# Pairwise bilinear interactions of 32 embedding fields feeding a three-layer tower

A Trainium2 kernel in raw Bass, and a series of changes to it. Each change is traced through the code, then its result is given.

The kernel runs four batch tiles of 512 rows; the first tile is written out and the other three form a loop on each engine. GpSimd gathers embedding rows, PE transposes them, ACT and DVE split each field into a high and a low part in `halves`, and the sync queue copies those into the six-slot ring `mov`. PE multiplies 248 chunks of pair weights by `mov` in 124 units, DVE multiplies each unit by the partner field into `prod`, PE sums the products with `sel` into `z_ps`, and a three-layer tower follows one tile later. In the first tile ACT and DVE split 30 raw weight groups into `w_ring` and the sync queue stores them to `w_split`, from which later tiles reload them. Each engine but GpSimd walks a list of events ("W", "T", "S" and others), and counted semaphores order the engines against one another.

## The inputs

The reference program's inputs, by name, type and shape:

~~~text
dense_ctx: float32 [2048, 16]
ids: int32 [2048, 32]
tbl_0: float32 [1250, 64]
tbl_1: float32 [1250, 64]
tbl_2: float32 [1250, 64]
tbl_3: float32 [1250, 64]
tbl_4: float32 [125000, 64]
tbl_5: float32 [125000, 64]
tbl_6: float32 [125000, 64]
tbl_7: float32 [1250, 64]
tbl_8: float32 [1250, 64]
tbl_9: float32 [1250, 64]
tbl_10: float32 [12500, 64]
tbl_11: float32 [1250, 64]
tbl_12: float32 [12500, 64]
tbl_13: float32 [1000, 64]
tbl_14: float32 [1000, 64]
tbl_15: float32 [1000, 64]
tbl_16: float32 [12500, 64]
tbl_17: float32 [1250, 64]
tbl_18: float32 [1250, 64]
tbl_19: float32 [1250, 64]
tbl_20: float32 [12500, 64]
tbl_21: float32 [12500, 64]
tbl_22: float32 [1250, 64]
tbl_23: float32 [1000, 64]
tbl_24: float32 [1000, 64]
tbl_25: float32 [1250, 64]
tbl_26: float32 [1000, 64]
tbl_27: float32 [1250, 64]
tbl_28: float32 [12500, 64]
tbl_29: float32 [1000, 64]
tbl_30: float32 [1000, 64]
tbl_31: float32 [1000, 64]
W_top1: float32 [512, 512]
b_top1: float32 [512]
W_top2: float32 [512, 256]
b_top2: float32 [256]
W_top3: float32 [256, 1]
L0_rec_w: float32 [496, 64, 64]
~~~

## The kernel

This version passes the check below.

~~~python
from contextlib import ExitStack
import concourse.bass as bass
import numpy as np
from concourse import mybir
FIELDS, EMBED, BATCH, DENSE = 32, 64, 2048, 16
H1, H2 = 512, 256
P = 128
TB = 512
TILES = BATCH // TB
BLOCKS = TB // P
TWINS = FIELDS // 2
def pair_row(i, j):
    return i * (2 * FIELDS - i - 1) // 2 + j - i - 1
def chunk_order():
    chunks = []
    for i in range(FIELDS - 2, -1, -1):
        chunks += [("twin", i, m) for m in range(i // 2 + 1, TWINS)]
        if i % 4 == 0:
            chunks.append(("odd", i, i // 4))
    return chunks
CHUNKS = chunk_order()
STEP = 4
STEPS = len(CHUNKS) // STEP
UNITS = len(CHUNKS) // 2
SLOTS = 32 // 2
ZBANKS = 4
TWIN_CHUNKS = [c for c in CHUNKS if c[0] == "twin"]
ODD = FIELDS // 4
LAG = 2
WG = 8
WGROUPS = len(TWIN_CHUNKS) // WG
WCOLS = WG * P
MLP = H1 // P + H2 // P + 1
def chunk_pairs(chunk):
    kind, i, m = chunk
    if kind == "twin":
        return [(i, 2 * m), (i, 2 * m + 1)]
    return [(4 * m, 4 * m + 1), (4 * m + 2, 4 * m + 3)]
def z_row(c, half):
    bank, step, group = c // (STEP * SLOTS), c % (STEP * SLOTS) // STEP, c % STEP
    return bank * P + 32 * group + 2 * step + half
def dense_row(d):
    return (ZBANKS - 1) * P + 32 * (d // 4) + 28 + d % 4
def tile_schedule():
    group_end = {}
    seen = 0
    for c, chunk in enumerate(CHUNKS):
        if chunk[0] == "twin":
            seen += 1
            if seen % WG == 0:
                group_end[seen // WG - 1] = c // STEP
    ev = [("W", 0), ("W", 1), ("W", 2), ("T", 0), ("R",), ("Z", ZBANKS - 1), ("T", 1), ("M", 0),
          ("T", 2), ("M", 1)]
    next_t, next_m = 3, 2
    for t in range(STEPS):
        lowest = min(i for _, i, _ in CHUNKS[STEP * t:STEP * t + STEP])
        while next_t < TWINS and lowest <= (35 if next_t <= 6 else 33) - 2 * next_t:
            ev.append(("T", next_t))
            next_t += 1
        ev.append(("S", t))
        ev += [("W", g + 3) for g in range(WGROUPS - 3) if group_end[g] == t]
        if next_m < MLP:
            ev.append(("M", next_m))
            next_m += 1
        if t == MLP:
            ev.append(("D",))
        if t >= SLOTS and (t - LAG) % SLOTS == SLOTS - 1:
            ev.append(("Z", t // SLOTS - 1))
    return ev
SCHEDULE = tile_schedule()
GATHER_RING, MOV_RING, W_RING, RAW_RING, PROD_RING = 8, 6, 4, 3, 6
CHUNK_OF_ODD = {m: c for c, (kind, _, m) in enumerate(CHUNKS) if kind == "odd"}
TWIN_INDEX = {c: n for n, c in enumerate(c for c, x in enumerate(CHUNKS) if x[0] == "twin")}
def last_unit_of_source(i):
    mine = [c for c, (kind, a, m) in enumerate(CHUNKS) if a == i or (kind == "odd" and i == 4 * m + 2)]
    return max(mine) // 2
def last_unit_of_group(g):
    return max(c for c, n in TWIN_INDEX.items() if n // WG == g) // 2
def mov_slot(i):
    return (FIELDS - 2 - i) % MOV_RING
def mov_uses(i):
    slot = mov_slot(i)
    per = len(range(slot, FIELDS - 1, MOV_RING))
    return per, (FIELDS - 2 - i) // MOV_RING + 1
def w_uses(g):
    return len(range(g % W_RING, WGROUPS, W_RING)), g // W_RING + 1
def tower_kernel(nc, ids, tables, dense, w_twin, w_odd, w1, b1, w2, b2, w3, out):
    fp32, f32r, i32 = mybir.dt.float32, mybir.dt.float32r, mybir.dt.int32
    ALU, ACT = mybir.AluOpType, mybir.ActivationFunctionType
    w_split = nc.dram_tensor("w_split", (WGROUPS, P, WCOLS), fp32, kind="Internal").ap()
    with ExitStack() as ctx:
        def sb(name, shape, dt=fp32):
            return ctx.enter_context(nc.sbuf_tensor(name, shape, dt))
        def ps(name, shape):
            return ctx.enter_context(nc.psum_tensor(name, shape, fp32))
        def sem(name):
            return ctx.enter_context(nc.semaphore(name))
        ids_sb = sb("ids_sb", [P, BLOCKS * FIELDS], i32)
        rows = sb("rows", [P, GATHER_RING, BLOCKS, P])
        vT = sb("vT", [P, TWINS, TB])
        v_odd = sb("v_odd", [P, 2, TB])
        halves = sb("halves", [P, 2, 2, TB], f32r)
        mov = sb("mov", [P, MOV_RING, 2, TB], f32r)
        w_raw = sb("w_raw", [P, RAW_RING, WCOLS])
        w_ring = sb("w_ring", [P, W_RING, WCOLS], f32r)
        w_odd_raw = sb("w_odd_raw", [P, ODD, 2, EMBED])
        w_odd_sb = sb("w_odd_sb", [P, ODD, 3, EMBED], f32r)
        prod = sb("prod", [P, PROD_RING, 2, TB])
        sel = sb("sel", [P, SLOTS, 32])
        ident = sb("ident", [P, P])
        z_sb = sb("z_sb", [P, ZBANKS, TB])
        h1_sb = sb("h1_sb", [P, H1 // P, TB])
        h2_sb = sb("h2_sb", [P, H2 // P, TB])
        y_sb = sb("y_sb", [1, TB])
        w1_sb = sb("w1_sb", [P, ZBANKS, H1])
        w2_sb = sb("w2_sb", [P, H1 // P, H2])
        w3_sb = sb("w3_sb", [P, H2 // P])
        b1_sb = sb("b1_sb", [P, H1 // P])
        b2_sb = sb("b2_sb", [P, H2 // P])
        proj = [ps(f"proj{n}", [P, 2, TB]) for n in range(2)]
        z_ps = [ps(f"z_ps{n}", [P, TB]) for n in range(2)]
        turn_ps = ps("turn_ps", [P, TB])
        mlp_ps = ps("mlp_ps", [P, TB])
        s_passed = sem("waits_passed")
        s_ids = sem("ids_loaded")
        s_rows = [sem(f"rows_gathered{n}") for n in range(GATHER_RING)]
        s_ident = sem("ident_made")
        s_sel = sem("sel_made")
        s_par = sem("parameters_loaded")
        s_oraw = sem("w_odd_loaded")
        s_ohi = sem("w_odd_hi")
        s_olo = sem("w_odd_split")
        s_raw = [sem(f"w_raw_loaded{n}") for n in range(RAW_RING)]
        s_whi = sem("w_hi")
        s_wsp = sem("w_split_done")
        s_scr = [sem(f"w_stored{n}") for n in range(W_RING)]
        s_w = [sem(f"w_loaded{n}") for n in range(W_RING)]
        s_turn = sem("turned")
        s_vt = sem("vt_written")
        s_hi = sem("e_hi")
        s_lo = sem("e_lo")
        s_mov = [sem(f"mov_loaded{n}") for n in range(MOV_RING)]
        s_vodd = [sem(f"v_odd_loaded{n}") for n in range(2)]
        s_proj = sem("projected")
        s_prod = sem("multiplied")
        s_red = sem("reduced")
        s_z = sem("z_copied")
        s_dense = sem("dense_loaded")
        s_tower = sem("tower_summed")
        s_act = sem("tower_activated")
        s_out = sem("out_stored")
        block = ctx.enter_context(nc.Block())
        def wait(eng, s, tile, per_tile, count):
            value = tile * per_tile + count
            if not isinstance(tile, int) or value > 0:
                eng.wait_ge(s, value)
            if not isinstance(tile, int) and eng in alone:
                eng.sem_inc(s_passed, 1)
        alone = []
        def over_tiles(eng, body):
            body(0)
            with eng.Fori(1, TILES) as tile:
                body(tile)
        @block.gpsimd
        def _(pool):
            alone.append(pool)
            pool.memset(ident[:, :], 0.0).then_inc(s_ident, 1)
            pool.wait_ge(s_ident, 1)
            pool.affine_select(out=ident[:, :], in_=ident[:, :], compare_op=ALU.not_equal, fill=1.0,
                               base=0, pattern=[[-1, P]], channel_multiplier=1).then_inc(s_ident, 1)
            def body(tile):
                for n in range(GATHER_RING):
                    wait(pool, s_rows[n], tile, 2 * 128, 0)
                pool.dma_start(ids_sb[:, :], ids[tile, :, :]).then_inc(s_ids, 16)
                wait(pool, s_ids, tile, 16, 16)
                for k in range(TWINS):
                    wait(pool, s_turn, tile, TWINS, k - GATHER_RING + 1)
                    for blk in range(BLOCKS):
                        for half in range(2):
                            field = 2 * (TWINS - 1 - k) + half
                            at = blk * FIELDS + field
                            pool.indirect_dma_start(
                                rows[:, k % GATHER_RING, blk, half * EMBED:(half + 1) * EMBED], None,
                                tables[field],
                                bass.IndirectOffsetOnAxis(ap=ids_sb[:, at:at + 1], axis=0),
                            ).then_inc(s_rows[k % GATHER_RING], 16)
            over_tiles(pool, body)
        @block.sync
        def _(sp):
            alone.append(sp)
            def load_raw(g):
                if g >= RAW_RING:
                    sp.wait_ge(s_wsp, g - RAW_RING + 1)
                for half in range(2):
                    sp.dma_start(w_raw[half * EMBED:(half + 1) * EMBED, g % RAW_RING, :],
                                 w_twin[g, :, :]).then_inc(s_raw[g % RAW_RING], 16)
            def store_split(g):
                sp.wait_ge(s_wsp, g + 1)
                sp.dma_start(w_split[g, :, :], w_ring[:, g % W_RING, :].bitcast(fp32)).then_inc(s_scr[g % W_RING], 16)
            def weights(tile, g):
                if isinstance(tile, int):
                    for n in ([0, 1] if g == 0 else [g + 1]):
                        if n < WGROUPS:
                            load_raw(n)
                    if g:
                        store_split(g - 1)
                    return
                before = g - W_RING if g >= W_RING else max(range(g % W_RING, WGROUPS, W_RING))
                wait(sp, s_proj, tile, UNITS, last_unit_of_group(before) + 1 - (UNITS if g < W_RING else 0))
                sp.wait_ge(s_scr[g % W_RING], 16 * w_uses(g)[1])
                sp.dma_start(w_ring[:, g % W_RING, :].bitcast(fp32), w_split[g, :, :]).then_inc(s_w[g % W_RING], 16)
            def sources(tile, k):
                m = TWINS - 1 - k
                wait(sp, s_lo, tile, TWINS, k + 1)
                for i in (2 * m + 1, 2 * m):
                    if i == FIELDS - 1:
                        continue
                    before = i + MOV_RING
                    if before <= FIELDS - 2:
                        wait(sp, s_proj, tile, UNITS, last_unit_of_source(before) + 1)
                    else:
                        before = min(x for x in range(FIELDS - 1) if mov_slot(x) == mov_slot(i))
                        wait(sp, s_proj, tile, UNITS, last_unit_of_source(before) + 1 - UNITS)
                    src = halves[(i % 2) * EMBED:(i % 2 + 1) * EMBED, k % 2, :, :].bitcast(fp32)
                    for half in range(2):
                        sp.dma_start(mov[half * EMBED:(half + 1) * EMBED, mov_slot(i), :, :].bitcast(fp32),
                                     src).then_inc(s_mov[mov_slot(i)], 16)
                if m % 2 == 0:
                    g = m // 2
                    wait(sp, s_vt, tile, TWINS, k + 1)
                    if g + 2 < ODD:
                        wait(sp, s_prod, tile, UNITS, CHUNK_OF_ODD[g + 2] // 2 + 1)
                    else:
                        wait(sp, s_prod, tile, UNITS, CHUNK_OF_ODD[g % 2] // 2 + 1 - UNITS)
                    for half in range(2):
                        sp.dma_start(v_odd[half * EMBED:(half + 1) * EMBED, g % 2, :],
                                     vT[EMBED:P, m + half, :]).then_inc(s_vodd[g % 2], 16)
            def dense_rows(tile):
                wait(sp, s_tower, tile, MLP, H1 // P - MLP)
                for q in range(4):
                    sp.dma_start(z_sb[32 * q + 28:32 * q + 32, ZBANKS - 1, :],
                                 dense[tile, 4 * q:4 * q + 4, :]).then_inc(s_dense, 16)
            def result(tile):
                wait(sp, s_act, tile, MLP, 1)
                sp.dma_start(out[tile - 1, :, :], y_sb[:, :]).then_inc(s_out, 16)
            def body(tile):
                first = isinstance(tile, int)
                for ev in SCHEDULE:
                    if ev[0] == "W":
                        weights(tile, ev[1])
                    elif ev[0] == "T":
                        sources(tile, ev[1])
                    elif ev[0] == "D":
                        dense_rows(tile)
                    elif ev == ("M", MLP - 1) and not first:
                        result(tile)
                if first:
                    store_split(WGROUPS - 1)
            over_tiles(sp, body)
            result(TILES)
            sp.wait_ge(s_out, 16 * TILES + 16)
        @block.scalar
        def _(act):
            for half in range(2):
                act.dma_start(w_odd_raw[half * EMBED:(half + 1) * EMBED, :, :, :], w_odd).then_inc(s_oraw, 16)
            act.dma_start(w1_sb[:, :, :], w1).then_inc(s_par, 16)
            act.dma_start(w2_sb[:, :, :], w2).then_inc(s_par, 16)
            act.dma_start(w3_sb[:, :], w3).then_inc(s_par, 16)
            act.dma_start(b1_sb[:, :], b1).then_inc(s_par, 16)
            act.dma_start(b2_sb[:, :], b2).then_inc(s_par, 16)
            act.sem_inc(s_act, 1)
            act.sem_inc(s_out, 16)
            act.wait_ge(s_oraw, 32)
            act.wait_ge(s_ohi, 1)
            act.activation(w_odd_sb[:, :, 0:3:2, :], w_odd_raw[:, :, :, :], ACT.Copy).then_inc(s_ohi, 1)
            act.wait_ge(s_par, 80)
            def weights_hi(g):
                act.wait_ge(s_raw[g % RAW_RING], 32 * (g // RAW_RING + 1))
                if g >= W_RING:
                    act.wait_ge(s_proj, last_unit_of_group(g - W_RING) + 1)
                    act.wait_ge(s_scr[g % W_RING], 16 * (g // W_RING))
                act.activation(w_ring[:, g % W_RING, :], w_raw[:, g % RAW_RING, :], ACT.Copy).then_inc(s_whi, 1)
            def turned(tile, k):
                m = TWINS - 1 - k
                wait(act, s_turn, tile, TWINS, k + 1)
                if k == 0:
                    wait(act, s_prod, tile, UNITS, 0)
                act.activation(vT[:, m, :], turn_ps[:, :], ACT.Copy).then_inc(s_vt, 1)
                before = m + 2 if k >= 2 else 1 - k
                for i in (2 * before, 2 * before + 1):
                    if i < FIELDS - 1:
                        per, use = mov_uses(i)
                        wait(act, s_mov[mov_slot(i)], tile, 32 * per, 32 * (use if k >= 2 else use - per))
                act.activation(halves[:, k % 2, 0, :], turn_ps[:, :], ACT.Copy).then_inc(s_hi, 1)
            def tower(tile, n, banks):
                mlp_ps = banks[n % len(banks)]
                wait(act, s_tower, tile, MLP, n + 1 - MLP)
                if n < H1 // P:
                    act.activation(h1_sb[:, n, :], mlp_ps[:, :], ACT.Relu,
                                   bias=b1_sb[:, n:n + 1]).then_inc(s_act, 1)
                elif n < MLP - 1:
                    c = n - H1 // P
                    act.activation(h2_sb[:, c, :], mlp_ps[:, :], ACT.Relu,
                                   bias=b2_sb[:, c:c + 1]).then_inc(s_act, 1)
                else:
                    wait(act, s_out, tile, 16, 0)
                    act.activation(y_sb[:, :], mlp_ps[0:1, :], ACT.Copy).then_inc(s_act, 1)
            def z_copy(tile, G):
                wait(act, s_red, tile, STEPS, SLOTS * (G + 1) if G < ZBANKS - 1 else 0)
                if G < ZBANKS - 1:
                    act.activation(z_sb[:, G, :], z_ps[G % 2][:, :], ACT.Copy).then_inc(s_z, 1)
                    return
                for q in range(4):
                    part = slice(32 * q, 32 * q + 28)
                    last = act.activation(z_sb[part, G, :], z_ps[G % 2][part, :], ACT.Copy)
                last.then_inc(s_z, 1)
            def body(tile):
                first = isinstance(tile, int)
                for ev in SCHEDULE:
                    if ev[0] == "W" and first:
                        weights_hi(ev[1])
                    elif ev[0] == "T":
                        turned(tile, ev[1])
                    elif ev[0] == "M" and not first:
                        tower(tile, ev[1], [mlp_ps])
                    elif ev[0] == "Z" and not (first and ev[1] == ZBANKS - 1):
                        z_copy(tile, ev[1])
            over_tiles(act, body)
            z_copy(TILES, ZBANKS - 1)
            for n in range(MLP):
                tower(TILES, n, [mlp_ps, turn_ps])
        @block.vector
        def _(dve):
            dve.memset(w_odd_sb[:, :, :, :].bitcast(fp32), 0.0).then_inc(s_ohi, 1)
            dve.memset(sel[:, :, :], 0.0).then_inc(s_sel, 1)
            dve.wait_ge(s_sel, 1)
            flat = sel[:, :, :].rearrange("p s c -> p (s c)")
            for half in range(2):
                last = 34 * (SLOTS - 1) + half
                dve.memset(flat[half * EMBED:(half + 1) * EMBED, half:last + 1:34], 1.0).then_inc(s_sel, 1)
            dve.wait_ge(s_ohi, 2)
            dve.tensor_tensor(w_odd_sb[EMBED:P, :, 0:3:2, :], w_odd_raw[EMBED:P, :, :, :],
                              w_odd_sb[EMBED:P, :, 0:3:2, :].bitcast(fp32), ALU.subtract).then_inc(s_olo, 1)
            def weights_lo(g):
                dve.wait_ge(s_whi, g + 1)
                dve.tensor_tensor(w_ring[EMBED:P, g % W_RING, :], w_raw[EMBED:P, g % RAW_RING, :],
                                  w_ring[EMBED:P, g % W_RING, :].bitcast(fp32), ALU.subtract).then_inc(s_wsp, 1)
            def lo(tile, k):
                wait(dve, s_vt, tile, TWINS, k + 1)
                wait(dve, s_hi, tile, TWINS, k + 1)
                dve.tensor_tensor(halves[:, k % 2, 1, :], vT[:, TWINS - 1 - k, :],
                                  halves[:, k % 2, 0, :].bitcast(fp32), ALU.subtract).then_inc(s_lo, 1)
            def multiply(tile, u):
                a, b = CHUNKS[2 * u], CHUNKS[2 * u + 1]
                wait(dve, s_proj, tile, UNITS, u + 1)
                before = u - PROD_RING if u >= PROD_RING else max(range(u, UNITS, PROD_RING)) - UNITS
                wait(dve, s_red, tile, STEPS, before // 2 + 1)
                if a[0] == b[0] == "twin" and a[2] < b[2]:
                    dve.tensor_tensor(prod[:, u % PROD_RING, :, :], proj[u % 2][:, :, :],
                                      vT[:, a[2]:b[2] + 1:b[2] - a[2], :], ALU.mult).then_inc(s_prod, 1)
                    return
                for n, (kind, _, m) in enumerate((a, b)):
                    if kind == "odd":
                        wait(dve, s_vodd[m % 2], tile, 32 * ODD // 2, 32 * ((ODD - 1 - m) // 2 + 1))
                    target = vT[:, m, :] if kind == "twin" else v_odd[:, m % 2, :]
                    last = dve.tensor_tensor(prod[:, u % PROD_RING, n, :], proj[u % 2][:, n, :], target, ALU.mult)
                last.then_inc(s_prod, 1)
            def body(tile):
                first = isinstance(tile, int)
                for ev in SCHEDULE:
                    if ev[0] == "W" and first:
                        weights_lo(ev[1])
                    elif ev[0] == "T":
                        lo(tile, ev[1])
                    elif ev[0] == "S":
                        multiply(tile, 2 * ev[1])
                        multiply(tile, 2 * ev[1] + 1)
            over_tiles(dve, body)
        @block.tensor
        def _(pe):
            pe.wait_ge(s_ident, 2)
            pe.wait_ge(s_sel, 3)
            pe.wait_ge(s_olo, 1)
            def turn(tile, k):
                wait(pe, s_rows[k % GATHER_RING], tile, 2 * 128, 128 * (k // GATHER_RING + 1))
                wait(pe, s_hi, tile, TWINS, k)
                for blk in range(BLOCKS):
                    last = pe.transpose(turn_ps[:, blk * P:(blk + 1) * P],
                                        rows[:, k % GATHER_RING, blk, :], ident[:, :])
                last.then_inc(s_turn, 1)
            def weights_ready(tile, g):
                if isinstance(tile, int):
                    pe.wait_ge(s_wsp, g + 1)
                else:
                    per, use = w_uses(g)
                    wait(pe, s_w[g % W_RING], tile, 16 * per, 16 * (use - per))
            def source_ready(tile, i):
                per, use = mov_uses(i)
                wait(pe, s_mov[mov_slot(i)], tile, 32 * per, 32 * use)
            def project(tile, u):
                wait(pe, s_prod, tile, UNITS, u - 1)
                for n in range(2):
                    c = 2 * u + n
                    kind, i, m = CHUNKS[c]
                    if kind == "twin":
                        w = TWIN_INDEX[c]
                        if w % WG == 0:
                            weights_ready(tile, w // WG)
                        if m == i // 2 + 1:
                            source_ready(tile, i)
                        wt = w_ring[:, (w // WG) % W_RING, (w % WG) * P:(w % WG + 1) * P]
                        parts = [(wt, i)]
                    else:
                        if m == ODD - 1:
                            source_ready(tile, i + 2)
                        wo = w_odd_sb[:, m, :, :].rearrange("p a l -> p (a l)")
                        parts = [(wo[:, 0:P], i), (wo[:, EMBED:EMBED + P], i + 2)]
                    passes = [(wt, src, part) for wt, src in parts for part in range(2)]
                    for x, (wt, src, part) in enumerate(passes):
                        last = pe.matmul(proj[u % 2][:, n, :], lhsT=wt, rhs=mov[:, mov_slot(src), part, :],
                                         start=(x == 0), stop=(x == len(passes) - 1))
                last.then_inc(s_proj, 1)
            def reduce(tile, t, ago=0):
                bank, slot = t // SLOTS, t % SLOTS
                wait(pe, s_prod, tile, UNITS, 2 * t + 2 - ago * UNITS)
                if slot == 0:
                    wait(pe, s_z, tile, ZBANKS, bank - 1)
                for q in range(STEP):
                    last = pe.matmul(z_ps[bank % 2][32 * q:32 * q + 32, :], lhsT=sel[:, slot, :],
                                     rhs=prod[:, (2 * t + q // 2) % PROD_RING, q % 2, :],
                                     start=(slot == 0), stop=(slot == SLOTS - 1 or t == STEPS - 1))
                last.then_inc(s_red, 1)
            def last_reductions(tile):
                for t in range(STEPS - LAG, STEPS):
                    reduce(tile, t, ago=1)
            def tower(tile, n, banks):
                mlp_ps = banks[n % len(banks)]
                if len(banks) > 1 and n == H1 // P + H2 // P:
                    wait(pe, s_act, tile, MLP, n + 1 - MLP)
                wait(pe, s_act, tile, MLP, n + 2 - len(banks) - MLP)
                if n == 0:
                    pe.wait_ge(s_par, 80)
                    wait(pe, s_z, tile, ZBANKS, -1)
                if n < H1 // P:
                    for G in range(ZBANKS):
                        if n == 0 and G == ZBANKS - 1:
                            wait(pe, s_z, tile, ZBANKS, 0)
                            wait(pe, s_dense, tile, 64, 0)
                        last = pe.matmul(mlp_ps[:, :], lhsT=w1_sb[:, G, n * P:(n + 1) * P], rhs=z_sb[:, G, :],
                                         start=(G == 0), stop=(G == ZBANKS - 1))
                elif n < MLP - 1:
                    c = n - H1 // P
                    for G in range(H1 // P):
                        if len(banks) > 1 and c == 0:
                            wait(pe, s_act, tile, MLP, G + 2 - MLP)
                        last = pe.matmul(mlp_ps[:, :], lhsT=w2_sb[:, G, c * P:(c + 1) * P], rhs=h1_sb[:, G, :],
                                         start=(G == 0), stop=(G == H1 // P - 1))
                else:
                    for G in range(H2 // P):
                        last = pe.matmul(mlp_ps[0:1, :], lhsT=w3_sb[:, G:G + 1], rhs=h2_sb[:, G, :],
                                         start=(G == 0), stop=(G == H2 // P - 1))
                last.then_inc(s_tower, 1)
            def body(tile):
                first = isinstance(tile, int)
                for ev in SCHEDULE:
                    if ev[0] == "T":
                        turn(tile, ev[1])
                    elif ev[0] == "M" and not first:
                        tower(tile, ev[1], [mlp_ps])
                    elif ev[0] == "S":
                        project(tile, 2 * ev[1])
                        if ev[1] >= LAG:
                            reduce(tile, ev[1] - LAG)
                        project(tile, 2 * ev[1] + 1)
                    elif ev[0] == "R" and not first:
                        last_reductions(tile)
            over_tiles(pe, body)
            last_reductions(TILES)
            for n in range(MLP):
                tower(TILES, n, [mlp_ps, turn_ps])
def kernel(**inputs):
    import concourse.bacc as bacc
    from concourse.bass_utils import run_bass_kernel_spmd
    a = {k: np.asarray(v) for k, v in inputs.items()}
    twin_rows = np.array([[pair_row(*p) for p in chunk_pairs(c)] for c in TWIN_CHUNKS])
    odd_rows = np.array([[pair_row(*p) for p in chunk_pairs(CHUNKS[CHUNK_OF_ODD[g]])] for g in range(ODD)])
    z_rows = np.zeros(ZBANKS * P, np.int64)
    for c, chunk in enumerate(CHUNKS):
        for half, p in enumerate(chunk_pairs(chunk)):
            z_rows[z_row(c, half)] = pair_row(*p)
    for d in range(DENSE):
        z_rows[dense_row(d)] = FIELDS * (FIELDS - 1) // 2 + d
    w = a["L0_rec_w"]
    arrays = {
        "ids": a["ids"].reshape(TILES, BLOCKS, P, FIELDS).transpose(0, 2, 1, 3).reshape(TILES, P, BLOCKS * FIELDS),
        "dense": a["dense_ctx"].reshape(TILES, TB, DENSE).transpose(0, 2, 1),
        "w_twin": w[twin_rows].reshape(WGROUPS, WG, 2, EMBED, EMBED).transpose(0, 3, 1, 2, 4)
                  .reshape(WGROUPS, EMBED, WCOLS),
        "w_odd": w[odd_rows].transpose(2, 0, 1, 3),
        "w1": a["W_top1"][z_rows].reshape(ZBANKS, P, H1).transpose(1, 0, 2),
        "b1": a["b_top1"].reshape(H1 // P, P).T,
        "w2": a["W_top2"].reshape(H1 // P, P, H2).transpose(1, 0, 2),
        "b2": a["b_top2"].reshape(H2 // P, P).T,
        "w3": a["W_top3"].reshape(H2 // P, P).T,
    }
    arrays |= {f"tbl_{f}": a[f"tbl_{f}"] for f in range(FIELDS)}
    arrays = {k: np.ascontiguousarray(v) for k, v in arrays.items()}
    nc = bacc.Bacc("TRN2", target_bir_lowering=False, num_devices=1)
    ap = {k: nc.dram_tensor(k, v.shape, mybir.dt.from_np(v.dtype), kind="ExternalInput").ap()
          for k, v in arrays.items()}
    out = nc.dram_tensor("out", (TILES, 1, TB), mybir.dt.float32, kind="ExternalOutput").ap()
    tower_kernel(nc, ap["ids"], [ap[f"tbl_{f}"] for f in range(FIELDS)], ap["dense"], ap["w_twin"], ap["w_odd"],
                 ap["w1"], ap["b1"], ap["w2"], ap["b2"], ap["w3"], out)
    r = run_bass_kernel_spmd(nc, [arrays], core_ids=[0])
    return r.results[0]["out"].reshape(BATCH, 1)
~~~

## The check

Each version is built for the chip and then run in the instruction-level simulator with its race detector on. The run must end, and the outputs must be finite and agree with the reference within bounds. A version can fail by a data race (a PSUM bank conflict among them), a semaphore race, a deadlock, NaN or inf, wrong values, a read of memory that it has not written, or a refusal by the build. The simulator fills memory that was never written with NaN and refuses most reads of bytes that still belong to an earlier tile.

## Change 1, to the kernel above

~~~diff
--- before.py
+++ after.py
@@ -41,7 +41,9 @@
     return bank * P + 32 * group + 2 * step + half
 def dense_row(d):
     return (ZBANKS - 1) * P + 32 * (d // 4) + 28 + d % 4
-def tile_schedule():
+GATHER_RING, MOV_RING, W_RING, RAW_RING, PROD_RING = 8, 6, 8, 3, 6
+W_AHEAD = 3
+def tile_schedule(first):
     group_end = {}
     seen = 0
     for c, chunk in enumerate(CHUNKS):
@@ -67,8 +69,6 @@
         if t >= SLOTS and (t - LAG) % SLOTS == SLOTS - 1:
             ev.append(("Z", t // SLOTS - 1))
     return ev
-SCHEDULE = tile_schedule()
-GATHER_RING, MOV_RING, W_RING, RAW_RING, PROD_RING = 8, 6, 4, 3, 6
 CHUNK_OF_ODD = {m: c for c, (kind, _, m) in enumerate(CHUNKS) if kind == "odd"}
 TWIN_INDEX = {c: n for n, c in enumerate(c for c, x in enumerate(CHUNKS) if x[0] == "twin")}
 def last_unit_of_source(i):
@@ -101,7 +101,7 @@
         v_odd = sb("v_odd", [P, 2, TB])
         halves = sb("halves", [P, 2, 2, TB], f32r)
         mov = sb("mov", [P, MOV_RING, 2, TB], f32r)
-        w_raw = sb("w_raw", [P, RAW_RING, WCOLS])
+        w_raw = sb("w_raw", [EMBED, RAW_RING, WCOLS])
         w_ring = sb("w_ring", [P, W_RING, WCOLS], f32r)
         w_odd_raw = sb("w_odd_raw", [P, ODD, 2, EMBED])
         w_odd_sb = sb("w_odd_sb", [P, ODD, 3, EMBED], f32r)
@@ -191,15 +191,13 @@
             def load_raw(g):
                 if g >= RAW_RING:
                     sp.wait_ge(s_wsp, g - RAW_RING + 1)
-                for half in range(2):
-                    sp.dma_start(w_raw[half * EMBED:(half + 1) * EMBED, g % RAW_RING, :],
-                                 w_twin[g, :, :]).then_inc(s_raw[g % RAW_RING], 16)
+                sp.dma_start(w_raw[:, g % RAW_RING, :], w_twin[g, :, :]).then_inc(s_raw[g % RAW_RING], 16)
             def store_split(g):
                 sp.wait_ge(s_wsp, g + 1)
                 sp.dma_start(w_split[g, :, :], w_ring[:, g % W_RING, :].bitcast(fp32)).then_inc(s_scr[g % W_RING], 16)
             def weights(tile, g):
                 if isinstance(tile, int):
-                    for n in ([0, 1] if g == 0 else [g + 1]):
+                    for n in (range(RAW_RING) if g == 0 else [g + RAW_RING - 1]):
                         if n < WGROUPS:
                             load_raw(n)
                     if g:
@@ -245,7 +243,7 @@
                 sp.dma_start(out[tile - 1, :, :], y_sb[:, :]).then_inc(s_out, 16)
             def body(tile):
                 first = isinstance(tile, int)
-                for ev in SCHEDULE:
+                for ev in tile_schedule(first):
                     if ev[0] == "W":
                         weights(tile, ev[1])
                     elif ev[0] == "T":
@@ -263,23 +261,23 @@
         def _(act):
             for half in range(2):
                 act.dma_start(w_odd_raw[half * EMBED:(half + 1) * EMBED, :, :, :], w_odd).then_inc(s_oraw, 16)
-            act.dma_start(w1_sb[:, :, :], w1).then_inc(s_par, 16)
-            act.dma_start(w2_sb[:, :, :], w2).then_inc(s_par, 16)
-            act.dma_start(w3_sb[:, :], w3).then_inc(s_par, 16)
-            act.dma_start(b1_sb[:, :], b1).then_inc(s_par, 16)
-            act.dma_start(b2_sb[:, :], b2).then_inc(s_par, 16)
             act.sem_inc(s_act, 1)
             act.sem_inc(s_out, 16)
             act.wait_ge(s_oraw, 32)
             act.wait_ge(s_ohi, 1)
             act.activation(w_odd_sb[:, :, 0:3:2, :], w_odd_raw[:, :, :, :], ACT.Copy).then_inc(s_ohi, 1)
-            act.wait_ge(s_par, 80)
+            def load_parameters():
+                act.dma_start(w1_sb[:, :, :], w1).then_inc(s_par, 16)
+                act.dma_start(w2_sb[:, :, :], w2).then_inc(s_par, 16)
+                act.dma_start(w3_sb[:, :], w3).then_inc(s_par, 16)
+                act.dma_start(b1_sb[:, :], b1).then_inc(s_par, 16)
+                act.dma_start(b2_sb[:, :], b2).then_inc(s_par, 16)
             def weights_hi(g):
-                act.wait_ge(s_raw[g % RAW_RING], 32 * (g // RAW_RING + 1))
+                act.wait_ge(s_raw[g % RAW_RING], 16 * (g // RAW_RING + 1))
                 if g >= W_RING:
                     act.wait_ge(s_proj, last_unit_of_group(g - W_RING) + 1)
                     act.wait_ge(s_scr[g % W_RING], 16 * (g // W_RING))
-                act.activation(w_ring[:, g % W_RING, :], w_raw[:, g % RAW_RING, :], ACT.Copy).then_inc(s_whi, 1)
+                act.activation(w_ring[0:EMBED, g % W_RING, :], w_raw[:, g % RAW_RING, :], ACT.Copy).then_inc(s_whi, 1)
             def turned(tile, k):
                 m = TWINS - 1 - k
                 wait(act, s_turn, tile, TWINS, k + 1)
@@ -316,15 +314,19 @@
                 last.then_inc(s_z, 1)
             def body(tile):
                 first = isinstance(tile, int)
-                for ev in SCHEDULE:
+                for ev in tile_schedule(first):
                     if ev[0] == "W" and first:
                         weights_hi(ev[1])
                     elif ev[0] == "T":
                         turned(tile, ev[1])
+                        if first and ev[1] == TWINS - 1:
+                            load_parameters()
                     elif ev[0] == "M" and not first:
                         tower(tile, ev[1], [mlp_ps])
                     elif ev[0] == "Z" and not (first and ev[1] == ZBANKS - 1):
                         z_copy(tile, ev[1])
+                if first:
+                    act.wait_ge(s_par, 80)
             over_tiles(act, body)
             z_copy(TILES, ZBANKS - 1)
             for n in range(MLP):
@@ -343,8 +345,8 @@
                               w_odd_sb[EMBED:P, :, 0:3:2, :].bitcast(fp32), ALU.subtract).then_inc(s_olo, 1)
             def weights_lo(g):
                 dve.wait_ge(s_whi, g + 1)
-                dve.tensor_tensor(w_ring[EMBED:P, g % W_RING, :], w_raw[EMBED:P, g % RAW_RING, :],
-                                  w_ring[EMBED:P, g % W_RING, :].bitcast(fp32), ALU.subtract).then_inc(s_wsp, 1)
+                dve.tensor_tensor(w_ring[EMBED:P, g % W_RING, :], w_raw[:, g % RAW_RING, :],
+                                  w_ring[0:EMBED, g % W_RING, :].bitcast(fp32), ALU.subtract).then_inc(s_wsp, 1)
             def lo(tile, k):
                 wait(dve, s_vt, tile, TWINS, k + 1)
                 wait(dve, s_hi, tile, TWINS, k + 1)
@@ -367,7 +369,7 @@
                 last.then_inc(s_prod, 1)
             def body(tile):
                 first = isinstance(tile, int)
-                for ev in SCHEDULE:
+                for ev in tile_schedule(first):
                     if ev[0] == "W" and first:
                         weights_lo(ev[1])
                     elif ev[0] == "T":
@@ -462,7 +464,7 @@
                 last.then_inc(s_tower, 1)
             def body(tile):
                 first = isinstance(tile, int)
-                for ev in SCHEDULE:
+                for ev in tile_schedule(first):
                     if ev[0] == "T":
                         turn(tile, ev[1])
                     elif ev[0] == "M" and not first:
~~~

The change stores one copy of each raw weight group on EMBED partitions of `w_raw`, deepens `W_RING` to 8, loads raw groups further ahead, and moves the parameter loads after the first tile's last turn. Two things are to be checked: whether `weights_hi` and `weights_lo` together fill all P partitions of each `w_ring` slot correctly, and whether every `tower` read of the parameters follows `s_par` reaching 80.

`load_raw` now issues one DMA of 64 rows that adds 16 to `s_raw[g % RAW_RING]`, and `weights_hi` waits for `16 * (g // RAW_RING + 1)`, one full load per use. ACT writes `w_ring[0:EMBED, ...]`. After `s_whi` reaches g + 1, DVE subtracts those 64 rows from the 64 rows of `w_raw` into `w_ring[EMBED:P, ...]`. PE and `store_split` wait for `s_wsp` at g + 1, so both see all 128 rows. A raw slot is reloaded after `s_wsp` reaches g - 2, when both readers of group g - 3 are done. Group 8 refills slot 0 after `s_proj` 5 and `s_scr[0]` 16, and store 0 is issued at "W" 1, so the slot is free.

`load_parameters` issues five DMAs of 16 each after the first tile's last `turned`, so 80 needs all five complete. ACT waits for 80 at the end of `body(0)`, and its towers run only in later tiles or after the loop. PE waits for 80 at `n == 0` of each tower, and its later tower matmuls follow that wait in program order. Every parameter read comes after the loads.

Verdict: it passes the check.

Result: the version passed the check.

## Change 2, on top of change 1

~~~diff
--- before.py
+++ after.py
@@ -42,6 +42,7 @@
 def dense_row(d):
     return (ZBANKS - 1) * P + 32 * (d // 4) + 28 + d % 4
 GATHER_RING, MOV_RING, W_RING, RAW_RING, PROD_RING = 8, 6, 8, 3, 6
+KEEP_FROM = 5
 W_AHEAD = 3
 def tile_schedule(first):
     group_end = {}
@@ -51,16 +52,33 @@
             seen += 1
             if seen % WG == 0:
                 group_end[seen // WG - 1] = c // STEP
-    ev = [("W", 0), ("W", 1), ("W", 2), ("T", 0), ("R",), ("Z", ZBANKS - 1), ("T", 1), ("M", 0),
-          ("T", 2), ("M", 1)]
-    next_t, next_m = 3, 2
+    def arrives(k):
+        return 3.12 * (k + 1) + 2.8
+    if first:
+        ev = [("W", 0), ("W", 1), ("T", 0), ("W", 2), ("W", 3), ("W", 4), ("T", 1), ("W", 5), ("W", 6), ("T", 2)]
+    else:
+        ev = [("W", 0), ("W", 1), ("W", 2), ("T", 0), ("R",), ("Z", ZBANKS - 1), ("T", 1), ("M", 0), ("T", 2),
+              ("M", 1)]
+    next_t, next_m, next_w, next_k, clock = 3, 2, 7 if first else W_AHEAD, 0, arrives(2) + 2
     for t in range(STEPS):
         lowest = min(i for _, i, _ in CHUNKS[STEP * t:STEP * t + STEP])
-        while next_t < TWINS and lowest <= (35 if next_t <= 6 else 33) - 2 * next_t:
+        needed = (FIELDS - 1 - lowest) // 2
+        while next_t < TWINS and (
+                next_t <= needed or first and clock >= arrives(next_t) and next_t <= needed + 1
+                or not first and lowest <= (35 if next_t <= 6 else 33) - 2 * next_t):
+            if next_t == needed:
+                clock = max(clock, arrives(next_t) + 2)
             ev.append(("T", next_t))
             next_t += 1
         ev.append(("S", t))
-        ev += [("W", g + 3) for g in range(WGROUPS - 3) if group_end[g] == t]
+        clock += 1
+        if first and t >= KEEP_FROM and next_k < next_w:
+            ev.append(("K", next_k))
+            next_k += 1
+        while next_w < WGROUPS and (next_w - W_AHEAD < 0 or group_end[next_w - W_AHEAD] <= t if not first else
+                                    next_w < W_RING or group_end[next_w - W_RING] <= t - 1 and next_w - W_RING < next_k):
+            ev.append(("W", next_w))
+            next_w += 1
         if next_m < MLP:
             ev.append(("M", next_m))
             next_m += 1
@@ -68,6 +86,8 @@
             ev.append(("D",))
         if t >= SLOTS and (t - LAG) % SLOTS == SLOTS - 1:
             ev.append(("Z", t // SLOTS - 1))
+    if first:
+        ev += [("K", g) for g in range(next_k, WGROUPS)]
     return ev
 CHUNK_OF_ODD = {m: c for c, (kind, _, m) in enumerate(CHUNKS) if kind == "odd"}
 TWIN_INDEX = {c: n for n, c in enumerate(c for c, x in enumerate(CHUNKS) if x[0] == "twin")}
@@ -101,7 +121,7 @@
         v_odd = sb("v_odd", [P, 2, TB])
         halves = sb("halves", [P, 2, 2, TB], f32r)
         mov = sb("mov", [P, MOV_RING, 2, TB], f32r)
-        w_raw = sb("w_raw", [EMBED, RAW_RING, WCOLS])
+        w_raw = sb("w_raw", [P, RAW_RING, WCOLS])
         w_ring = sb("w_ring", [P, W_RING, WCOLS], f32r)
         w_odd_raw = sb("w_odd_raw", [P, ODD, 2, EMBED])
         w_odd_sb = sb("w_odd_sb", [P, ODD, 3, EMBED], f32r)
@@ -191,7 +211,9 @@
             def load_raw(g):
                 if g >= RAW_RING:
                     sp.wait_ge(s_wsp, g - RAW_RING + 1)
-                sp.dma_start(w_raw[:, g % RAW_RING, :], w_twin[g, :, :]).then_inc(s_raw[g % RAW_RING], 16)
+                for half in range(2):
+                    sp.dma_start(w_raw[half * EMBED:(half + 1) * EMBED, g % RAW_RING, :],
+                                 w_twin[g, :, :]).then_inc(s_raw[g % RAW_RING], 16)
             def store_split(g):
                 sp.wait_ge(s_wsp, g + 1)
                 sp.dma_start(w_split[g, :, :], w_ring[:, g % W_RING, :].bitcast(fp32)).then_inc(s_scr[g % W_RING], 16)
@@ -200,8 +222,6 @@
                     for n in (range(RAW_RING) if g == 0 else [g + RAW_RING - 1]):
                         if n < WGROUPS:
                             load_raw(n)
-                    if g:
-                        store_split(g - 1)
                     return
                 before = g - W_RING if g >= W_RING else max(range(g % W_RING, WGROUPS, W_RING))
                 wait(sp, s_proj, tile, UNITS, last_unit_of_group(before) + 1 - (UNITS if g < W_RING else 0))
@@ -250,10 +270,10 @@
                         sources(tile, ev[1])
                     elif ev[0] == "D":
                         dense_rows(tile)
+                    elif ev[0] == "K":
+                        store_split(ev[1])
                     elif ev == ("M", MLP - 1) and not first:
                         result(tile)
-                if first:
-                    store_split(WGROUPS - 1)
             over_tiles(sp, body)
             result(TILES)
             sp.wait_ge(s_out, 16 * TILES + 16)
~~~

The change gives the first tile its own event order, moves `store_split` to "K" events from step 5, and makes `w_raw` P partitions wide with two loads per group. Two things are to be checked: whether each "K" store precedes, on every engine's path, the reuse of its `w_ring` slot, and whether the `w_raw` and `w_ring` operands in `weights_hi` and `weights_lo` span equal partition counts.

In the first tile "W" g for g of 8 or more is appended only when `next_w - W_RING < next_k`, so "K" g - 8 stands earlier in the list that sync, ACT, DVE and PE walk. `weights_hi` also waits for `s_scr[g % W_RING]` at `16 * (g // W_RING)`; for group 8 that is the 16 from "K" 0, placed after step 5. The reuse order holds.

`w_raw` is now declared `[P, RAW_RING, WCOLS]`, so `w_raw[:, g % RAW_RING, :]` spans 128 partitions. `weights_hi` still writes `w_ring[0:EMBED, g % W_RING, :]`, which spans 64. The Trainium skill's SBUF page says that an operand's partitions come from dim 0 and that an instruction carries a single active-channel count, so one ACTIVATE cannot have 64 partitions out and 128 in.

`weights_lo` pairs the same 128 rows with 64, and `s_raw` now gains 32 per group while `weights_hi` still counts 16. The scalar block is built before the vector block and its first event is "W" 0, so `weights_hi(0)` is met first, before any semaphore counts.

Verdict: the build refuses it.

Result: the version was refused by the build.

~~~text
AssertionError: activation partition size mismatch: AP[0] has 64 partitions, AP[1] has 128 partitions
  line 350, in _: over_tiles(act, body)
  line 181, in over_tiles: body(0)
  line 339, in body: weights_hi(ev[1])
  line 300, in weights_hi: act.activation(w_ring[0:EMBED, g % W_RING, :], w_raw[:, g % RAW_RING, :], ACT.Copy).then_inc(s_whi, 1)
~~~

## Change 3, on top of change 1

~~~diff
--- before.py
+++ after.py
@@ -42,6 +42,7 @@
 def dense_row(d):
     return (ZBANKS - 1) * P + 32 * (d // 4) + 28 + d % 4
 GATHER_RING, MOV_RING, W_RING, RAW_RING, PROD_RING = 8, 6, 8, 3, 6
+KEEP_FROM = 8
 W_AHEAD = 3
 def tile_schedule(first):
     group_end = {}
@@ -51,16 +52,33 @@
             seen += 1
             if seen % WG == 0:
                 group_end[seen // WG - 1] = c // STEP
-    ev = [("W", 0), ("W", 1), ("W", 2), ("T", 0), ("R",), ("Z", ZBANKS - 1), ("T", 1), ("M", 0),
-          ("T", 2), ("M", 1)]
-    next_t, next_m = 3, 2
+    def arrives(k):
+        return 3.12 * (k + 1) + 2.8
+    if first:
+        ev = [("W", 0), ("W", 1), ("T", 0), ("W", 2), ("W", 3), ("W", 4), ("T", 1), ("W", 5), ("W", 6), ("T", 2)]
+    else:
+        ev = [("W", 0), ("W", 1), ("W", 2), ("T", 0), ("R",), ("Z", ZBANKS - 1), ("T", 1), ("M", 0), ("T", 2),
+              ("M", 1)]
+    next_t, next_m, next_w, next_k, clock = 3, 2, 7 if first else W_AHEAD, 0, arrives(2) + 2
     for t in range(STEPS):
         lowest = min(i for _, i, _ in CHUNKS[STEP * t:STEP * t + STEP])
-        while next_t < TWINS and lowest <= (35 if next_t <= 6 else 33) - 2 * next_t:
+        needed = (FIELDS - 1 - lowest) // 2
+        while next_t < TWINS and (
+                next_t <= needed or first and clock >= arrives(next_t) and next_t <= needed + 1
+                or not first and lowest <= (35 if next_t <= 6 else 33) - 2 * next_t):
+            if next_t == needed:
+                clock = max(clock, arrives(next_t) + 2)
             ev.append(("T", next_t))
             next_t += 1
         ev.append(("S", t))
-        ev += [("W", g + 3) for g in range(WGROUPS - 3) if group_end[g] == t]
+        clock += 1
+        if first and t >= KEEP_FROM and next_k < next_w:
+            ev.append(("K", next_k))
+            next_k += 1
+        while next_w < WGROUPS and (next_w - W_AHEAD < 0 or group_end[next_w - W_AHEAD] <= t if not first else
+                                    next_w < W_RING or group_end[next_w - W_RING] <= t - 1 and next_w - W_RING < next_k):
+            ev.append(("W", next_w))
+            next_w += 1
         if next_m < MLP:
             ev.append(("M", next_m))
             next_m += 1
@@ -68,6 +86,8 @@
             ev.append(("D",))
         if t >= SLOTS and (t - LAG) % SLOTS == SLOTS - 1:
             ev.append(("Z", t // SLOTS - 1))
+    if first:
+        ev += [("K", g) for g in range(next_k, WGROUPS)]
     return ev
 CHUNK_OF_ODD = {m: c for c, (kind, _, m) in enumerate(CHUNKS) if kind == "odd"}
 TWIN_INDEX = {c: n for n, c in enumerate(c for c, x in enumerate(CHUNKS) if x[0] == "twin")}
@@ -200,8 +220,6 @@
                     for n in (range(RAW_RING) if g == 0 else [g + RAW_RING - 1]):
                         if n < WGROUPS:
                             load_raw(n)
-                    if g:
-                        store_split(g - 1)
                     return
                 before = g - W_RING if g >= W_RING else max(range(g % W_RING, WGROUPS, W_RING))
                 wait(sp, s_proj, tile, UNITS, last_unit_of_group(before) + 1 - (UNITS if g < W_RING else 0))
@@ -250,10 +268,10 @@
                         sources(tile, ev[1])
                     elif ev[0] == "D":
                         dense_rows(tile)
+                    elif ev[0] == "K":
+                        store_split(ev[1])
                     elif ev == ("M", MLP - 1) and not first:
                         result(tile)
-                if first:
-                    store_split(WGROUPS - 1)
             over_tiles(sp, body)
             result(TILES)
             sp.wait_ge(s_out, 16 * TILES + 16)
~~~

The change gives the first tile its own order of "W" and "T" events and moves `store_split` out of `weights` into "K" events starting at step 8. Two things are to be checked: whether each `s_scr` wait in `weights_hi` is met by a "K" that `sync` can reach first, and whether a "T" placed one ahead of `needed` leaves the `s_proj` waits in `sources` satisfiable.

All engines but GpSimd walk one first-tile list. "W" 7 follows step 0, and each later "W" g needs `next_w - W_RING < next_k`, so "K" g - 8 stands before it. "K" 0 and then "W" 8 follow step 8. `weights_hi(8)` waits for 16 on `s_scr[0]`, which "K" 0 supplies; group 16 waits for 32, from "K" 0 and "K" 8. `next_k < next_w` puts "W" k before "K" k, and raw group k is loaded at "W" k - 2, or at "W" 0 for groups 0 and 1, so sync reaches each store with its inputs ahead of it.

"T" k loads sources 31 - 2k and 30 - 2k over 37 - 2k and 36 - 2k. The constants put "T" 11 before step 23, "T" 13 before 34 and "T" 15 before 47. They wait for the last chunks of sources 14, 10 and 6, chunks 94, 137 and 188, which lie in those same steps: `s_proj` 48, 69 and 95. PE first needs what they load at steps 28, 40 and 54. `turned(11)` waits only for its transpose and for the sources of "T" 9, freed by unit 29. PE therefore issues those units and sync proceeds. Every other "T" waits on an earlier step or on none.

Verdict: it passes the check.

Result: the version passed the check.

## Change 4, on top of change 3

~~~diff
--- before.py
+++ after.py
@@ -42,7 +42,7 @@
 def dense_row(d):
     return (ZBANKS - 1) * P + 32 * (d // 4) + 28 + d % 4
 GATHER_RING, MOV_RING, W_RING, RAW_RING, PROD_RING = 8, 6, 8, 3, 6
-KEEP_FROM = 8
+KEEP_FROM = 5
 W_AHEAD = 3
 def tile_schedule(first):
     group_end = {}
~~~

The change lowers `KEEP_FROM` from 8 to 5, so the first tile's "K" stores, and the "W" events that depend on them, may enter the schedule three steps earlier. Two things are to be checked: whether `store_split` can always get its `s_wsp` count without work queued behind it on `sync`, and whether `weights_hi` refills a `w_ring` slot only after its projections and store have finished.

With 5, "K" 0 follows step 5, when "W" 0 to "W" 7 are already listed, and one "K" follows per step while `next_k < next_w`. `store_split(k)` waits for `s_wsp` at k + 1, which is `weights_lo` of groups 0 to k. One of the tightest cases is "K" 18: "W" 18 comes after step 23 and "K" 18 after step 24. Raw group 18 was loaded at "W" 16, after step 19. `weights_hi(18)` needs `s_proj` 46, from step 22, and 32 on `s_scr[2]`, from "K" 2 and "K" 10. All of these stand before "K" 18, so nothing behind it on sync is needed.

`weights_hi(8)` waits for `s_proj` 5, since group 0 ends with chunk 8 in unit 4, and for 16 on `s_scr[0]`. A slot's next store waits for `s_wsp` of its next group, so each multiple of 16 is reached by finished stores alone. `weights_lo` writes the upper rows after `s_whi`, behind both waits. "W" 11 follows step 9, while group 3 ends in step 8. No slot is refilled under a reader.

Verdict: it passes the check.

Result: the version passed the check.

## Change 5, on top of change 3

~~~diff
--- before.py
+++ after.py
@@ -42,7 +42,6 @@
 def dense_row(d):
     return (ZBANKS - 1) * P + 32 * (d // 4) + 28 + d % 4
 GATHER_RING, MOV_RING, W_RING, RAW_RING, PROD_RING = 8, 6, 8, 3, 6
-KEEP_FROM = 8
 W_AHEAD = 3
 def tile_schedule(first):
     group_end = {}
@@ -59,7 +58,7 @@
     else:
         ev = [("W", 0), ("W", 1), ("W", 2), ("T", 0), ("R",), ("Z", ZBANKS - 1), ("T", 1), ("M", 0), ("T", 2),
               ("M", 1)]
-    next_t, next_m, next_w, next_k, clock = 3, 2, 7 if first else W_AHEAD, 0, arrives(2) + 2
+    next_t, next_m, next_w, clock = 3, 2, 7 if first else W_AHEAD, arrives(2) + 2
     for t in range(STEPS):
         lowest = min(i for _, i, _ in CHUNKS[STEP * t:STEP * t + STEP])
         needed = (FIELDS - 1 - lowest) // 2
@@ -72,11 +71,8 @@
             next_t += 1
         ev.append(("S", t))
         clock += 1
-        if first and t >= KEEP_FROM and next_k < next_w:
-            ev.append(("K", next_k))
-            next_k += 1
         while next_w < WGROUPS and (next_w - W_AHEAD < 0 or group_end[next_w - W_AHEAD] <= t if not first else
-                                    next_w < W_RING or group_end[next_w - W_RING] <= t - 1 and next_w - W_RING < next_k):
+                                    next_w < W_RING or group_end[next_w - W_RING] <= t - 1):
             ev.append(("W", next_w))
             next_w += 1
         if next_m < MLP:
@@ -86,8 +82,6 @@
             ev.append(("D",))
         if t >= SLOTS and (t - LAG) % SLOTS == SLOTS - 1:
             ev.append(("Z", t // SLOTS - 1))
-    if first:
-        ev += [("K", g) for g in range(next_k, WGROUPS)]
     return ev
 CHUNK_OF_ODD = {m: c for c, (kind, _, m) in enumerate(CHUNKS) if kind == "odd"}
 TWIN_INDEX = {c: n for n, c in enumerate(c for c, x in enumerate(CHUNKS) if x[0] == "twin")}
@@ -220,6 +214,8 @@
                     for n in (range(RAW_RING) if g == 0 else [g + RAW_RING - 1]):
                         if n < WGROUPS:
                             load_raw(n)
+                    if g:
+                        store_split(g - 1)
                     return
                 before = g - W_RING if g >= W_RING else max(range(g % W_RING, WGROUPS, W_RING))
                 wait(sp, s_proj, tile, UNITS, last_unit_of_group(before) + 1 - (UNITS if g < W_RING else 0))
@@ -268,10 +264,10 @@
                         sources(tile, ev[1])
                     elif ev[0] == "D":
                         dense_rows(tile)
-                    elif ev[0] == "K":
-                        store_split(ev[1])
                     elif ev == ("M", MLP - 1) and not first:
                         result(tile)
+                if first:
+                    store_split(WGROUPS - 1)
             over_tiles(sp, body)
             result(TILES)
             sp.wait_ge(s_out, 16 * TILES + 16)
~~~

The change removes the "K" events, has `weights` call `store_split(g - 1)` at each first-tile "W" again, and stores the last group at the end of that tile. Two things are to be checked: whether the store that each `s_scr` wait in `weights_hi` needs is issued before `sync` can block on that group, and whether later-tile loads into `w_ring` follow the final stores from the same slots.

For g from 1 to 27, `weights` at "W" g issues `load_raw(g + 2)` and `store_split(g - 1)`, and both wait for `s_wsp` at g. `weights_hi(g)` needs the store of group g - 8, which sync issues at "W" g - 7. For group 8 that is 16 on `s_scr[0]` from store 0, issued at "W" 1, while "W" 8 follows step 3. Sync first waits directly for group 8 at "W" 9, where `load_raw(11)` wants `s_wsp` 9. In general sync at "W" g needs group g - 1, whose slot was stored at "W" g - 8, so no circle forms.

The last groups, 22 to 29, sit in slots 6, 7 and 0 to 5, and store 29 closes `body(0)`. The first loop load of group 0 goes to slot 0 after `s_proj` 104, the end of group 24, and after 16 on `s_scr[0]`; group 24 waits for 64, its own store. Store 24 and that load are both sync copies of 128 partitions over the same 16 engines. The Trainium skill's DMA page says that on one engine's queue an earlier descriptor has finished reading when a later one completes. The loads follow the stores' reads.

Verdict: it passes the check.

Result: the version passed the check.

## Change 6, on top of change 3

~~~diff
--- before.py
+++ after.py
@@ -42,7 +42,6 @@
 def dense_row(d):
     return (ZBANKS - 1) * P + 32 * (d // 4) + 28 + d % 4
 GATHER_RING, MOV_RING, W_RING, RAW_RING, PROD_RING = 8, 6, 8, 3, 6
-KEEP_FROM = 8
 W_AHEAD = 3
 def tile_schedule(first):
     group_end = {}
@@ -53,13 +52,13 @@
             if seen % WG == 0:
                 group_end[seen // WG - 1] = c // STEP
     def arrives(k):
-        return 3.12 * (k + 1) + 2.8
+        return 2.9 * (k + 1) + 2.7
     if first:
         ev = [("W", 0), ("W", 1), ("T", 0), ("W", 2), ("W", 3), ("W", 4), ("T", 1), ("W", 5), ("W", 6), ("T", 2)]
     else:
         ev = [("W", 0), ("W", 1), ("W", 2), ("T", 0), ("R",), ("Z", ZBANKS - 1), ("T", 1), ("M", 0), ("T", 2),
               ("M", 1)]
-    next_t, next_m, next_w, next_k, clock = 3, 2, 7 if first else W_AHEAD, 0, arrives(2) + 2
+    next_t, next_m, next_w, clock = 3, 2, 7 if first else W_AHEAD, arrives(2) + 1.5
     for t in range(STEPS):
         lowest = min(i for _, i, _ in CHUNKS[STEP * t:STEP * t + STEP])
         needed = (FIELDS - 1 - lowest) // 2
@@ -67,16 +66,13 @@
                 next_t <= needed or first and clock >= arrives(next_t) and next_t <= needed + 1
                 or not first and lowest <= (35 if next_t <= 6 else 33) - 2 * next_t):
             if next_t == needed:
-                clock = max(clock, arrives(next_t) + 2)
+                clock = max(clock, arrives(next_t) + 2.2)
             ev.append(("T", next_t))
             next_t += 1
         ev.append(("S", t))
         clock += 1
-        if first and t >= KEEP_FROM and next_k < next_w:
-            ev.append(("K", next_k))
-            next_k += 1
         while next_w < WGROUPS and (next_w - W_AHEAD < 0 or group_end[next_w - W_AHEAD] <= t if not first else
-                                    next_w < W_RING or group_end[next_w - W_RING] <= t - 1 and next_w - W_RING < next_k):
+                                    next_w < W_RING or group_end[next_w - W_RING] <= t - 1):
             ev.append(("W", next_w))
             next_w += 1
         if next_m < MLP:
@@ -86,8 +82,6 @@
             ev.append(("D",))
         if t >= SLOTS and (t - LAG) % SLOTS == SLOTS - 1:
             ev.append(("Z", t // SLOTS - 1))
-    if first:
-        ev += [("K", g) for g in range(next_k, WGROUPS)]
     return ev
 CHUNK_OF_ODD = {m: c for c, (kind, _, m) in enumerate(CHUNKS) if kind == "odd"}
 TWIN_INDEX = {c: n for n, c in enumerate(c for c, x in enumerate(CHUNKS) if x[0] == "twin")}
@@ -220,6 +214,8 @@
                     for n in (range(RAW_RING) if g == 0 else [g + RAW_RING - 1]):
                         if n < WGROUPS:
                             load_raw(n)
+                    if g:
+                        store_split(g - 1)
                     return
                 before = g - W_RING if g >= W_RING else max(range(g % W_RING, WGROUPS, W_RING))
                 wait(sp, s_proj, tile, UNITS, last_unit_of_group(before) + 1 - (UNITS if g < W_RING else 0))
@@ -268,10 +264,10 @@
                         sources(tile, ev[1])
                     elif ev[0] == "D":
                         dense_rows(tile)
-                    elif ev[0] == "K":
-                        store_split(ev[1])
                     elif ev == ("M", MLP - 1) and not first:
                         result(tile)
+                if first:
+                    store_split(WGROUPS - 1)
             over_tiles(sp, body)
             result(TILES)
             sp.wait_ge(s_out, 16 * TILES + 16)
~~~

The change removes the "K" events, returns `store_split` to `weights` and the first tile's end, and alters the `arrives` and `clock` constants that place first-tile "T" events. Two things are to be checked: whether the resulting "T" order leaves every `s_proj` and `s_mov` wait in `sources` and `turned` satisfiable, and whether each `w_ring` slot is stored to `w_split` before `weights_hi` overwrites it.

The new constants put "T" 4 before step 2, "T" 6 before 6, "T" 7 before 9, "T" 8 before 12 and "T" 9 before 15. "T" 4 waits for `s_proj` 2 from step 0, "T" 7 for 17 from step 8, and "T" 9 for 30 from step 14. "T" 11, 13 and 15 stand before steps 23, 34 and 47 and wait for units 47, 68 and 94 of those steps. PE uses their sources first in steps 28, 40 and 54, so it issues those units without them. `turned(k)` waits on `s_mov` for the sources of "T" k - 2; for "T" 11 these are 13 and 12, which "T" 9 loads after unit 29. Each wait has its increment ahead.

"W" 8 follows step 3, since group 0 ends in step 2. `weights_hi(8)` waits for `s_proj` 5 and for 16 on `s_scr[0]`, from store 0 issued at "W" 1. Group 16 waits for 32, and store 8 was issued at "W" 9. Sync at "W" g needs only `s_wsp` g, which earlier "W" events supply. Each slot is stored before it is overwritten.

Verdict: it passes the check.

Result: the version passed the check.
